# A change to a kernel

A Trainium2 kernel in raw Bass. Each change is traced through the code before it is run; then its result is given, and at the end why.

## The inputs

From the reference program:

~~~python
kernel_name = 'mk_early_fusion_embed_d1_tok_img768_r4_368948'
~~~

The reference program's inputs, by name, type and shape:

~~~text
x: float32 [4, 3, 224, 224]
x_txt: int32 [4, 512]
L0_tok_W: float32 [192, 768]
L0_tok_b: float32 [192]
L0_txt_basin_coords: float32 [32000, 64]
L0_txt_proj_w: float32 [192, 64]
L0_txt_norm_w: float32 [192]
L0_attn_time_decay: float32 [192]
L0_attn_time_first: float32 [192]
L0_attn_time_mix_k: float32 [1, 1, 192]
L0_attn_time_mix_v: float32 [1, 1, 192]
L0_attn_time_mix_r: float32 [1, 1, 192]
L0_attn_Wk: float32 [192, 192]
L0_attn_Wv: float32 [192, 192]
L0_attn_Wr: float32 [192, 192]
L0_attn_Wo: float32 [192, 192]
L0_ffn_Wg: float32 [192, 8]
L0_ffn_W1: float32 [8, 192, 384]
L0_ffn_b1: float32 [8, 384]
L0_ffn_W2: float32 [8, 384, 192]
L0_ffn_b2: float32 [8, 192]
~~~

## The kernel

This version passes the check below. Parts that the changes do not touch are left out, as marked.

~~~python
import concourse.bass as bass
from concourse import mybir
from contextlib import ExitStack
B, CH, HW, PATCH = 4, 3, 224, 16
D, PD, BASIN, VOCAB = 192, CH * PATCH * PATCH, 64, 32000
NP_, NT = (HW // PATCH) ** 2, 512
T = NP_ + NT
E, H = 8, 384
DA, DB = 128, D - 128
PAIR = 2
ROUNDS = B // PAIR
KP, KH, MOVE = PD // 128, H // 128, T // 2
TILES = [(0, NP_ // 2), (NP_ // 2, NP_ // 2)] + [(NP_ + 128 * j, 128) for j in range(NT // 128)]
NTILE = len(TILES)
NIMG = NP_ // 2
K = 2
EXP_TILES = -(-PAIR * T // 128)
SLOT_TILES = (K * PAIR * T + E * 127) // 128
SLOTS = SLOT_TILES * ROUNDS * 128
EPS, LN_EPS, RMS_EPS, MAXNORM = 1e-15, 1e-5, 1e-8, 1.0 - 0.004
ZMAX = 1.0 - 1e-7
def build(nc, xp, tokw, tokb, ids, basin, projt, normw, chan, attwa, attwb,
          w1a, w1b, w2, b2, wga, wgb, out, slot_x, slot_y):
    fp32, i32, u32 = mybir.dt.float32, mybir.dt.int32, mybir.dt.uint32
    ALU, ACT, AX = mybir.AluOpType, mybir.ActivationFunctionType, mybir.AxisListType
    ctx = ExitStack()
    with ctx:
        def sb(name, shape, dt=fp32):
            return ctx.enter_context(nc.sbuf_tensor(name, shape, dt))
        def sem(name):
            return ctx.enter_context(nc.semaphore(name))
        ident = sb("ident", [128, 128])
        ones = sb("ones", [128, 1])
        eiota = sb("eiota", [128, E])
        tokw_s = sb("tokw_s", [128, KP, D])
        tokb_s = sb("tokb_s", [128, D])
        normw_s = sb("normw_s", [128, D])
        projt_s = sb("projt_s", [BASIN, D])
        chan_s = sb("chan_s", [128, 5, 2])
        unmix = sb("unmix", [128, 5, 2])
        attwa_s = sb("attwa_s", [128, 4, D])
# ... lines 42 to 58 left out
        rin = sb("rin", [128, PAIR * 4])
        carry, carryp = sb("carry", [1, 1]), sb("carryp", [1, 2])
        h = sb("h", [128, B * NTILE, D])
        nrm2 = sb("nrm2", [128, PAIR * NTILE, D])
# ... lines 63 to 65 left out
        x3 = sb("x3", [128, 3, T + 1])
        xm = sb("xm", [128, 3, 3, T])
        zb = sb("zb", [128, 2, T])
        kvr = sb("kvr", [128, 3, 3, T])
        kvrf = kvr[:].rearrange("p m l t -> p (m l t)")
        NPX = KP * PAIR * NP_
        xsq, xp_s = (kvrf[:, n * NPX:(n + 1) * NPX].rearrange("p (k c) -> p k c", k=KP) for n in range(2))
        osc = sb("osc", [128, T + 1])
        psc = sb("psc", [128, T + 1])
        qsc = sb("qsc", [128, T + 1])
        dif = sb("dif", [128, 4, T])
        ex = sb("ex", [128, 4, T])
        exf = ex[:].rearrange("p s t -> p (s t)")
        emb = exf[:, 0:PAIR * 4 * D].rearrange("p (j d) -> p j d", d=D)
        rowt = exf[0:BASIN, PAIR * 4 * D:PAIR * 4 * (D + 128)].rearrange("p (j n) -> p j n", n=128)
        nrm = exf[:, 0:PAIR * NTILE * D].rearrange("p (n d) -> p n d", d=D)
        bv = sb("bv", [128, T])
        num = sb("num", [128, T])
        scr, scra = num[:, 0:D], num[:, D:2 * D]
        nu2 = sb("nu2", [128, T])
        den = sb("den", [128, T])
        ys = kvr[:, 0]
        na, nb, gatet = xm[:, 0, 0:PAIR, :], xm[0:DB, 1, 0:PAIR, :], xm[0:E, 2, 0:PAIR, :]
        sc = sb("sc", [128, PAIR * NTILE, E])
        m8 = sb("m8", [128, PAIR * NTILE, 8])
        i8 = sb("i8", [128, PAIR * NTILE, 8], u32)
        ixf = sb("ixf", [128, PAIR * NTILE, 2])
        pr = sb("pr", [128, 4, PAIR * NTILE])
        oh = sb("oh", [128, K, E, PAIR * NTILE])
        ohw = sb("ohw", [128, K, E, PAIR * NTILE])
        gate = sb("gate", [128, PAIR * NTILE, E])
        vmask = sb("vmask", [128, PAIR * NTILE])
        before = sb("before", [128, 128])
# ... lines 99 to 113 left out
        posg = sb("posg", [128, ROUNDS, K * PAIR * NTILE], u32)
        diff = dif[:].rearrange("p s t -> p (s t)")
        def pair_of(start, width):
            return [diff[:, start + n * width:start + (n + 1) * width] for n in range(2)]
        xin, hid, xta, xtb, hidt, yo = (pair_of(a, w) for a, w in
                                        ((0, D), (384, H), (1152, 128), (1408, 128), (1664, H), (2432, D)))
        NYG = K * PAIR * NTILE
        yg = [f[:, 0:NYG * D].rearrange("p (n d) -> p n d", d=D)
              for f in (xm[:].rearrange("p m l t -> p (m l t)"), kvrf)]
        NZ = SLOT_TILES * ROUNDS // 4
        zeros = xm[:].rearrange("p m l t -> p (m l t)")[:, 0:NZ * D]
        bank = [ctx.enter_context(nc.psum_tensor(f"bank{n}", [128, 512], fp32)) for n in range(8)]
        ids_in, emb_w_in, att_w_in, ffn_w_in = sem("ids_in"), sem("emb_w_in"), sem("att_w_in"), sem("ffn_w_in")
        xp_in, rows_in, out_done = sem("xp_in"), sem("rows_in"), sem("out_done")
        pool_c, vec_c, idc_ready = sem("pool_c"), sem("vec_c"), sem("idc_ready")
        vec = sem("vec")
        xsq_ready, img_mm, img_sb, img_S = sem("xsq_ready"), sem("img_mm"), sem("img_sb"), sem("img_S")
        a_act, a_vec = sem("a_act"), sem("a_vec")
        rowr_ready, rowt_mm, rowt_ready = sem("rowr_ready"), sem("rowt_mm"), sem("rowt_ready")
        emb_mm, emb_sb, ss_ready, rms_ready = sem("emb_mm"), sem("emb_sb"), sem("ss_ready"), sem("rms_ready")
        var_ready, std_ready, nrm_ready = sem("var_ready"), sem("std_ready"), sem("nrm_ready")
        tr_mm, tr_done = sem("tr_mm"), sem("tr_done")
        z_ready, z_used, xm_ready, kvr_mm, kvr_ready = (sem("z_ready"), sem("z_used"), sem("xm_ready"),
                                                        sem("kvr_mm"), sem("kvr_ready"))
        dif_ready, clip_ready, ex_ready, t2_ready, ys_ready = (sem("dif_ready"), sem("clip_ready"),
                                                               sem("ex_ready"), sem("t2_ready"), sem("ys_ready"))
        o_mm, o_added = sem("o_mm"), sem("o_added")
        gate_mm, gap_ready, e2_ready, gate_ready = sem("gate_mm"), sem("gap_ready"), sem("e2_ready"), sem("gate_ready")
        gt_mm, gt_ready, bias_mm, bias_added = sem("gt_mm"), sem("gt_ready"), sem("bias_mm"), sem("bias_added")
        zeros_set, zeros_in, mask_ready, rank_mm = sem("zeros_set"), sem("zeros_in"), sem("mask_ready"), sem("rank_mm")
        pos_ready, scattered, emap_ready = sem("pos_ready"), sem("scattered"), sem("emap_ready")
        x_in = [sem("x_in0"), sem("x_in1")]
        y_out = [sem("y_out0"), sem("y_out1")]
        xt_mm, xt_ready, up_mm, hid_ready = sem("xt_mm"), sem("xt_ready"), sem("up_mm"), sem("hid_ready")
        ht_mm, ht_ready, down_mm, yo_ready = sem("ht_mm"), sem("ht_ready"), sem("down_mm"), sem("yo_ready")
        y_added = sem("y_added")
        posg_ready, gathered, h_final = sem("posg_ready"), [sem("gathered0"), sem("gathered1")], sem("h_final")
        IMG_T = [(b * NTILE + t, b * NP_ + t * NIMG) for b in range(PAIR) for t in range(2)]
        TXT_T = [b * NTILE + 2 + j for b in range(PAIR) for j in range(4)]
        ALL_T = [(b, t, *TILES[t]) for b in range(PAIR) for t in range(NTILE)]
        TRG = [(b, t0, t1, TILES[t0][0], sum(TILES[t][1] for t in range(t0, t1)))
               for b in range(PAIR) for t0, t1 in ((0, 4), (4, 6))]
        LN = 2
        NG = 2 * len(TRG)
        NKVR = 3 * 3 * 2
        NSLOT = ROUNDS * SLOT_TILES
        NALL = PAIR * NTILE
        VEC = 107
        block = ctx.enter_context(nc.Block())
        def hr(i, g, p):
            return h[0:p, bass.ds(i * NALL + g, 1), :].rearrange("p o d -> p (o d)")
        def cleared(n):
            return slot_x[n * NZ * 128:(n + 1) * NZ * 128, :].rearrange("(p j) d -> p (j d)", p=128)
        @block.sync
        def _(sp):
            sp.dma_start(ids_s[:], ids).then_inc(ids_in, 16)
            for dst, src in ((tokw_s, tokw), (tokb_s, tokb.partition_broadcast(128)),
                             (normw_s, normw.partition_broadcast(128)), (projt_s, projt)):
                sp.dma_start(dst[:], src).then_inc(emb_w_in, 16)
            for dst, src in ((chan_s, chan), (attwa_s, attwa), (attwb_s, attwb)):
                sp.dma_start(dst[:], src).then_inc(att_w_in, 16)
            for dst, src in ((w1a_s, w1a), (w1b_s, w1b), (w2_s, w2), (b2_s, b2), (wga_s, wga), (wgb_s, wgb)):
                sp.dma_start(dst[:], src).then_inc(ffn_w_in, 16)
            sp.wait_ge(zeros_set, 1)
            for n in range(3):
                sp.dma_start(cleared(n), zeros).then_inc(zeros_in, 16)
            def load(s, par):
                sp.dma_start(xin[par], slot_x[bass.ds(s * 128, 128), :]).then_inc(x_in[par], 16)
            def store(s, par):
                sp.wait_ge(yo_ready, s + 1)
                sp.dma_start(slot_y[bass.ds(s * 128, 128), :], yo[par]).then_inc(y_out[par], 16)
            sp.wait_ge(scattered, 16 + 16 * NYG)
            sp.wait_ge(ys_ready, ROUNDS * 3)
            load(0, 0)
            load(1, 1)
# ... lines 189 to 191 left out
            def rows_and_answers(lo, hi):
                with sp.Fori(lo // 2, hi // 2) as q:
                    for par in range(2):
                        s = q * 2 + par
                        sp.wait_ge(xt_mm, s - 1)
                        load(s, par)
                        store(s - 4, par)
# ... lines 199 to 203 left out
            with sp.Fori(0, ROUNDS) as i:
                sp.wait_ge(h_final, i + 1)
                for b in range(PAIR):
                    for kind in (slice(0, 2), slice(2, NTILE)):
                        t0, p = TILES[kind][0]
                        n = len(TILES[kind])
                        dst = out[bass.ds(i * PAIR + b, 1), t0:t0 + n * p, :].rearrange("o (t p) d -> p (o t) d", p=p)
                        sp.dma_start(dst, h[0:p, bass.ds(i * NALL + b * NTILE + kind.start, n), :]).then_inc(out_done, 16)
            sp.wait_ge(out_done, 16 * 2 * PAIR * ROUNDS)
        @block.gpsimd
        def _(pool):
            nc.gpsimd.memset(ones[:], 1.0).then_inc(pool_c, 1)
            nc.gpsimd.memset(ident[:], 0.0).then_inc(pool_c, 1)
            nc.gpsimd.iota(eiota[:], [[1, E]], base=0, channel_multiplier=0,
                           allow_small_or_imprecise_dtypes=True).then_inc(pool_c, 1)
            pool.wait_ge(pool_c, 3)
            nc.gpsimd.affine_select(out=ident[:], in_=ident[:], compare_op=ALU.not_equal, fill=1.0, base=0,
                                    pattern=[[-1, 128]], channel_multiplier=1).then_inc(pool_c, 1)
            nc.gpsimd.memset(zeros, 0.0).then_inc(zeros_set, 1)
            pool.wait_ge(idc_ready, 1)
            for j in range(B * 4):
                nc.gpsimd.indirect_dma_start(
                    out=rows[:, j, :], out_offset=None, in_=basin,
                    in_offset=bass.IndirectOffsetOnAxis(ap=idc[:, j:j + 1], axis=0)).then_inc(rows_in, 16)
            pool.wait_ge(zeros_set, 1)
            pool.dma_start(cleared(3), zeros).then_inc(scattered, 16)
            nc.gpsimd.memset(all1[:], 1.0).then_inc(pool_c, 1)
            nc.gpsimd.memset(vmask[:], 1.0).then_inc(pool_c, 1)
            nc.gpsimd.iota(thr[:], [[128, EXP_TILES]], base=0, channel_multiplier=0,
                           allow_small_or_imprecise_dtypes=True).then_inc(pool_c, 1)
            nc.gpsimd.iota(siota[:], [[1, SLOT_TILES]], base=0, channel_multiplier=0,
                           allow_small_or_imprecise_dtypes=True).then_inc(pool_c, 1)
            pool.wait_ge(pool_c, 8)
            nc.gpsimd.affine_select(out=before[:], in_=all1[:], compare_op=ALU.is_gt, fill=0.0, base=0,
                                    pattern=[[1, 128]], channel_multiplier=-1).then_inc(pool_c, 1)
            for b in range(PAIR):
                cols = vmask[:, b * NTILE:b * NTILE + 2]
                nc.gpsimd.affine_select(out=cols, in_=cols, compare_op=ALU.is_gt, fill=0.0, base=NIMG,
                                        pattern=[[0, 2]], channel_multiplier=-1).then_inc(pool_c, 1)
            with pool.Fori(0, ROUNDS) as i:
                for l in range(3):
                    g = i * 3 + l
                    pool.wait_ge(dif_ready, g + 1)
                    nc.gpsimd.tensor_tensor(carryp[:, 0:1], ones[0:1, :], ones[0:1, :], op=ALU.mult)
                    for s in range(2):
                        nc.gpsimd.tensor_scalar(dif[:, 2 + s, :], dif[:, s, :], 3e38, 0.0, op0=ALU.min, op1=ALU.max)\
                            .then_inc(clip_ready, 1)
                    for s in range(2):
                        nc.gpsimd.tensor_scalar(dif[:, s, :], dif[:, s, :], 0.0, -3e38, op0=ALU.min, op1=ALU.max)\
                            .then_inc(clip_ready, 1)
                    pool.wait_ge(ex_ready, g * 4 + 4)
                    nc.gpsimd.tensor_tensor(nu2[:], ex[:, 3, :], kvr[:, 1, l, :], op=ALU.mult).then_inc(t2_ready, 1)
                pool.wait_ge(zeros_in, 16 * 3)
                pool.wait_ge(scattered, 16)
                pool.wait_ge(pos_ready, i + 1)
                nc.gpsimd.tensor_tensor(carryp[:, 1:2], ones[0:1, :], ones[0:1, :], op=ALU.mult)
                for n, (b, t, off, p) in enumerate(ALL_T):
                    for k in range(K):
                        c = k * NALL + n
                        nc.gpsimd.indirect_dma_start(
                            out=slot_x, out_offset=bass.IndirectOffsetOnAxis(ap=pos[0:p, c:c + 1], axis=0),
                            in_=nrm2[0:p, n, :], in_offset=None).then_inc(scattered, 16)
            for i in range(ROUNDS):
                pool.wait_ge(posg_ready, 1)
                for par in range(2):
                    pool.wait_ge(y_out[par], 16 * SLOT_TILES // 2 * (i + 1))
                for n, (b, t, off, p) in enumerate(ALL_T):
                    for k in range(K):
                        c = k * NALL + n
                        nc.gpsimd.indirect_dma_start(
                            out=yg[i][0:p, c, :], out_offset=None, in_=slot_y[0:(i + 1) * SLOT_TILES * 128, :],
                            in_offset=bass.IndirectOffsetOnAxis(ap=posg[0:p, i, c:c + 1], axis=0))\
                            .then_inc(gathered[i], 16)
        @block.scalar
        def _(act):
            with act.Fori(0, ROUNDS) as i:
# ... lines 280 to 294 left out
                act.wait_ge(a_vec, i * 4 + 3)
                nc.scalar.activation(st[:, 10, :], st[:, 9, :], ACT.Tanh, scale=0.5).then_inc(a_act, 1)
                for q in range(4):
                    act.wait_ge(a_vec, i * 4 + 4)
# ... lines 299 to 304 left out
                for g in range(2):
                    act.wait_ge(rowt_mm, i * 2 + g + 1)
                    nc.scalar.activation(rowt[:, 4 * g:4 * g + 4, :], bank[2 + g][0:BASIN, :].rearrange(
                        "p (j n) -> p j n", j=4), ACT.Copy).then_inc(rowt_ready, 1)
                for j in range(PAIR * 4):
                    act.wait_ge(emb_sb, i * 4 + j // 2 + 1)
# ... lines 311 to 314 left out
                act.wait_ge(ss_ready, (i + 1) * PAIR * 4)
                nc.scalar.activation(rin[:], ss[:], ACT.Sqrt, scale=1.0 / D, bias=eps_s[:, 1:2]).then_inc(rms_ready, 1)
                def layer_norm(n, dst):
                    act.wait_ge(var_ready, i * LN + n + 1)
                    nc.scalar.activation(rstd[:], mv[:, :, 1], ACT.Sqrt, bias=eps_s[:, 0:1]).then_inc(std_ready, 1)
                    for g in range(NG):
                        act.wait_ge(tr_mm, (i * LN + n) * NG + g + 1)
                        b, _, _, c0, cn = TRG[g // 2]
                        src = bank[g][0:DA if g % 2 == 0 else DB, 0:cn]
                        nc.scalar.activation(dst(b, g % 2, c0, cn), src, ACT.Copy).then_inc(tr_done, 1)
                layer_norm(0, lambda b, part, c0, cn:
                           x3[:, b, 1 + c0:1 + c0 + cn] if part == 0 else
                           x3[DB * b:DB * b + DB, 2, 1 + c0:1 + c0 + cn])
                act.wait_ge(tr_done, (i * LN + 1) * NG)
                act.wait_ge(att_w_in, 16 * 3)
                for m in range(3):
                    for l in range(3):
                        n = m * 3 + l
                        act.wait_ge(vec_c, 3)
                        if n >= 2:
                            act.wait_ge(xm_ready, i * 9 + n - 1)
                        nc.scalar.activation(zb[:, n % 2, :], x3[:, l, 0:T], ACT.Copy,
                                             scale=unmix[:, 2 + m, l // 2:l // 2 + 1]).then_inc(z_ready, 1)
                for n in range(NKVR):
                    m, l, half = n // 6, n // 2 % 3, n % 2
                    act.wait_ge(kvr_mm, i * NKVR + n + 1)
                    nc.scalar.activation(kvr[:, m, l, half * MOVE:half * MOVE + MOVE], bank[n % 8][:, 0:MOVE],
                                         ACT.Exp if m == 2 else ACT.Copy,
                                         scale=-1.0 if m == 2 else 1.0).then_inc(kvr_ready, 1)
                for l in range(3):
                    g = i * 3 + l
                    for s, (src, sign) in enumerate(((2, -1.0), (3, -1.0), (0, 1.0), (1, 1.0))):
                        act.wait_ge(clip_ready, g * 4 + s + 1)
                        nc.scalar.activation(ex[:, EXI[s], :], dif[:, src, :], ACT.Exp, scale=sign).then_inc(ex_ready, 1)
                layer_norm(1, lambda b, part, c0, cn: (na if part == 0 else nb)[:, b, c0:c0 + cn])
                act.wait_ge(gap_ready, i + 1)
                nc.scalar.activation(pr[:, 1, :], pr[:, 0, :], ACT.Exp).then_inc(e2_ready, 1)
                for g in range(len(TRG)):
                    act.wait_ge(gt_mm, i * len(TRG) + g + 1)
                    b, _, _, c0, cn = TRG[g]
                    nc.scalar.activation(gatet[:, b, c0:c0 + cn], bank[g][0:E, 0:cn], ACT.Copy).then_inc(gt_ready, 1)
            def gelu(s, par, first=False):
                act.wait_ge(up_mm, s + 1)
                if not first:
                    act.wait_ge(ht_mm, s - 1)
                nc.scalar.activation(hid[par], bank[2 + par][:, 0:H], ACT.Gelu).then_inc(hid_ready, 1)
            def answer(s, par, first=False):
                act.wait_ge(down_mm, s + 1)
                if not first:
                    act.wait_ge(y_out[par], y_stored(s, par))
                nc.scalar.activation(yo[par], bank[6 + par][:, 0:D], ACT.Copy).then_inc(yo_ready, 1)
            def y_stored(s, par):
                return s * 8 - 8 * par
# ... lines 368 to 381 left out
        def _(pe):
            pe.wait_ge(pool_c, 4)
            pe.wait_ge(emb_w_in, 16 * 4)
            with pe.Fori(0, ROUNDS) as i:
                pe.wait_ge(xp_in, 16 * i + 16)
                pe.wait_ge(xsq_ready, i + 1)
                for q in range(4):
# ... lines 389 to 396 left out
                    for k in range(KP):
                        last = nc.tensor.matmul(bank[q % 2][0:NIMG, D:D + 1], xsq[:, k, c0:c0 + NIMG], ones[:],
                                                start=(k == 0), stop=(k == KP - 1))
                    last.then_inc(img_mm, 1)
# ... lines 401 to 411 left out
                def transposes(n):
                    for g in range(NG):
                        b, t0, t1, c0, _ = TRG[g // 2]
                        f0, fn = (0, DA) if g % 2 == 0 else (DA, DB)
                        for t in range(t0, t1):
                            if g % 2 == 0:
                                pe.wait_ge(nrm_ready, (i * LN + n) * NALL + b * NTILE + t + 1)
                            off, p = TILES[t]
                            last = nc.tensor.transpose(bank[g][0:fn, off - c0:off - c0 + p],
                                                       (nrm, nrm2)[n][0:p, b * NTILE + t, f0:f0 + fn], ident[0:p, 0:p])
                        last.then_inc(tr_mm, 1)
                transposes(0)
                pe.wait_ge(att_w_in, 16 * 3)
                for n in range(NKVR):
                    m, l, half = n // 6, n // 2 % 3, n % 2
                    pe.wait_ge(xm_ready, i * 9 + 3 * m + 3)
                    if n >= 8:
                        pe.wait_ge(kvr_ready, i * NKVR + n - 7)
                    cols = slice(half * MOVE, half * MOVE + MOVE)
                    outs = [(l, 0, DA, 0)] if l < 2 else [(b, DA, D, DB * b) for b in range(PAIR)]
                    for b, o0, o1, at in outs:
                        dst = bank[n % 8][at:at + o1 - o0, 0:MOVE]
                        nc.tensor.matmul(dst, attwa_s[:, m, o0:o1], xm[:, m, b, cols], start=True, stop=False)
                        last = nc.tensor.matmul(dst, attwb_s[DB * b:DB * b + DB, m, o0:o1],
                                                xm[DB * b:DB * b + DB, m, 2, cols], start=False, stop=True)
                    last.then_inc(kvr_mm, 1)
                for n, (b, t, off, p) in enumerate(ALL_T):
                    pe.wait_ge(ys_ready, i * 3 + 3)
                    if n >= 8:
                        pe.wait_ge(o_added, i * NALL + n - 7)
                    dst = bank[n % 8][0:p, 0:D]
                    nc.tensor.matmul(dst, ys[:, b, off:off + p], attwa_s[:, 3, :], start=True, stop=False)
                    nc.tensor.matmul(dst, ys[DB * b:DB * b + DB, 2, off:off + p], attwb_s[DB * b:DB * b + DB, 3, :],
                                     start=False, stop=True).then_inc(o_mm, 1)
                transposes(1)
                pe.wait_ge(tr_done, (i + 1) * LN * NG)
                pe.wait_ge(ffn_w_in, 16 * 6)
                for n, (b, t, off, p) in enumerate(ALL_T):
                    dst = bank[7][0:p, E * n:E * n + E]
                    nc.tensor.matmul(dst, na[:, b, off:off + p], wga_s[:], start=True, stop=False)
                    last = nc.tensor.matmul(dst, nb[:, b, off:off + p], wgb_s[:], start=False, stop=True)
                last.then_inc(gate_mm, 1)
                pe.wait_ge(mask_ready, i + 1)
# ... lines 455 to 458 left out
                pe.wait_ge(gate_ready, i + 1)
                for g in range(len(TRG)):
                    b, t0, t1, c0, _ = TRG[g]
                    for t in range(t0, t1):
# ... lines 463 to 465 left out
                    last.then_inc(gt_mm, 1)
                pe.wait_ge(gt_ready, (i + 1) * len(TRG))
                for n, (b, t, off, p) in enumerate(ALL_T):
                    if n >= 3:
                        pe.wait_ge(bias_added, i * NALL + n - 2)
                    nc.tensor.matmul(bank[4 + n % 3][0:p, 0:D], gatet[:, b, off:off + p], b2_s[:],
                                     start=True, stop=True).then_inc(bias_mm, 1)
            def transpose_x(s, par, first=False):
                pe.wait_ge(x_in[par], s * 8 + 16 - 8 * par)
                if not first:
                    pe.wait_ge(xt_ready, s - 1)
                nc.tensor.transpose(bank[par][:, 0:128], xin[par][:, 0:DA], ident[:])
                nc.tensor.transpose(bank[par][0:DB, 128:256], xin[par][:, DA:D], ident[:]).then_inc(xt_mm, 1)
            def up(s, par, e, first=False):
                pe.wait_ge(xt_ready, s + 1)
                if not first:
                    pe.wait_ge(hid_ready, s - 1)
                dst = bank[2 + par][:, 0:H]
                nc.tensor.matmul(dst, xta[par], w1a_s[:, bass.ds(e, 1), :].rearrange("p o n -> p (o n)"),
                                 start=True, stop=False)
                nc.tensor.matmul(dst, xtb[par][0:DB + 1, :], w1b_s[:, bass.ds(e, 1), :].rearrange("p o n -> p (o n)"),
                                 start=False, stop=True).then_inc(up_mm, 1)
            def transpose_h(s, par, first=False):
                pe.wait_ge(hid_ready, s + 1)
                if not first:
                    pe.wait_ge(ht_ready, s - 1)
                for j in range(KH):
                    last = nc.tensor.transpose(bank[4 + par][:, 128 * j:128 * j + 128],
                                               hid[par][:, 128 * j:128 * j + 128], ident[:])
                last.then_inc(ht_mm, 1)
            def down(s, par, e, first=False):
                pe.wait_ge(ht_ready, s + 1)
                if not first:
                    pe.wait_ge(yo_ready, s - 1)
                for j in range(KH):
                    last = nc.tensor.matmul(bank[6 + par][:, 0:D], hidt[par][:, 128 * j:128 * j + 128],
                                            w2_s[:, bass.ds(e, 1), j, :].rearrange("p o n -> p (o n)"),
                                            start=(j == 0), stop=(j == KH - 1))
                last.then_inc(down_mm, 1)
            def expert(s):
                return pe.value_load(emap[0:1, bass.ds(s, 1)], min_val=0, max_val=E - 1)
            def slot_tile(s, par, first_down=False, first_x=False, first=False, next_x=True):
                up(s, par, expert(s), first=first)
                if next_x:
                    transpose_x(s + 1, 1 - par, first=first_x)
                down(s - 1, 1 - par, expert(s - 1), first=first_down)
                transpose_h(s, par, first=first)
# ... lines 513 to 525 left out
        def _(dve):
            V = nc.vector
            V.memset(x3[:, :, 0:1], 0.0)
            V.memset(slot0[:], 0.0)
            V.memset(osc[:, 0:1], -1e38).then_inc(o_mm, 1)
            V.memset(psc[:, 0:1], 0.0)
            V.memset(qsc[:, 0:1], 0.0)
# ... lines 533 to 540 left out
            dve.wait_ge(vec, 2)
            V.tensor_scalar(idc[:], idf[:, 1, :], 0.0, float(VOCAB - 1), op0=ALU.max, op1=ALU.min).then_inc(idc_ready, 1)
            dve.wait_ge(emb_w_in, 16 * 4)
            V.tensor_tensor_reduce(out=scr, in0=tokb_s[:], in1=tokb_s[:], scale=1.0, scalar=0.0,
# ... lines 545 to 547 left out
            dve.wait_ge(att_w_in, 16 * 3)
            V.tensor_scalar(unmix[:], chan_s[:], -1.0, 1.0, op0=ALU.mult, op1=ALU.add).then_inc(vec_c, 1)
            dve.wait_ge(vec_c, 3)
            dve.wait_ge(pool_c, 11)
            PRE = 3
            with dve.Fori(0, ROUNDS) as i:
                steps = [0]
                def link(ins, alone=False):
                    steps[0] += 1
                    ins.then_inc(vec, 1)
                    dve.wait_ge(vec, i * VEC + PRE + steps[0])
                    if alone:
                        V.memset(carry[:], 0.0)
# ... lines 561 to 571 left out
                def row(n):
                    return st[:, n, :]
# ... lines 574 to 627 left out
                link(V.reciprocal(row(22), row(21)))
                link(V.tensor_scalar(row(22), row(22), MAXNORM, 1.0, op0=ALU.mult, op1=ALU.min))
                for q in range(4):
                    g = IMG_T[q][0]
                    V.tensor_scalar(hr(i, g, NIMG), hr(i, g, NIMG), st[:, 22, q:q + 1], None, op0=ALU.mult)
                dve.wait_ge(rms_ready, i + 1)
                link(V.reciprocal(rin[:], rin[:]))
                for j, g in enumerate(TXT_T):
                    last = V.scalar_tensor_tensor(hr(i, g, 128), emb[:, j, :], rin[:, j:j + 1], normw_s[:],
                                                  op0=ALU.mult, op1=ALU.mult)
                link(last, alone=True)
                def layer_norm(n):
                    for g, (b, t, off, p) in enumerate(ALL_T):
                        last = V.bn_stats(bn[0:p, g, :], hr(i, g, p))
                    link(last, alone=True)
                    for g, (b, t, off, p) in enumerate(ALL_T):
                        last = V.bn_aggr(mv[0:p, g, :], bn[0:p, g, :])
                    last.then_inc(var_ready, 1)
                    dve.wait_ge(std_ready, i * LN + n + 1)
                    link(V.reciprocal(rstd[:], rstd[:]))
                    for g, (b, t, off, p) in enumerate(ALL_T):
                        V.tensor_scalar((nrm, nrm2)[n][0:p, g, :], hr(i, g, p), mv[0:p, g, 0:1], rstd[0:p, g:g + 1],
                                        op0=ALU.subtract, op1=ALU.mult).then_inc(nrm_ready, 1)
                layer_norm(0)
                dve.wait_ge(scattered, 16)
                dve.wait_ge(zeros_in, 16 * 3)
                dve.wait_ge(tr_done, (i * LN + 1) * NG)
                for m in range(3):
                    for l in range(3):
                        n = m * 3 + l
                        dve.wait_ge(z_ready, i * 9 + n + 1)
                        V.scalar_tensor_tensor(xm[:, m, l, :], x3[:, l, 1:T + 1], chan_s[:, 2 + m, l // 2:l // 2 + 1],
                                               zb[:, n % 2, :], op0=ALU.mult, op1=ALU.add).then_inc(xm_ready, 1)
                for l in range(3):
                    g = i * 3 + l
                    k, v, er = (kvr[:, m, l, :] for m in range(3))
                    w, u = chan_s[:, 0, l // 2:l // 2 + 1], chan_s[:, 1, l // 2:l // 2 + 1]
                    dve.wait_ge(kvr_ready, i * NKVR + 2 * l + 2)
                    link(V.tensor_tensor_scan(osc[:, 1:T + 1], w.to_broadcast([128, T]), k, -1e38,
                                              op0=ALU.add, op1=ALU.max))
                    V.scalar_tensor_tensor(dif[:, 0, :], osc[:, 0:T], w, k, op0=ALU.add, op1=ALU.subtract)
                    V.scalar_tensor_tensor(dif[:, 1, :], k, u, osc[:, 0:T], op0=ALU.add, op1=ALU.subtract)\
                        .then_inc(dif_ready, 1)
                    dve.wait_ge(kvr_ready, i * NKVR + 6 + 2 * l + 2)
                    dve.wait_ge(ex_ready, g * 4 + 1)
                    link(V.tensor_tensor(bv[:], ex[:, 0, :], v, op=ALU.mult))
                    dve.wait_ge(ex_ready, g * 4 + 3)
                    V.tensor_tensor_scan(psc[:, 1:T + 1], ex[:, 2, :], bv[:], 0.0, op0=ALU.mult, op1=ALU.add)
                    link(V.tensor_tensor_scan(qsc[:, 1:T + 1], ex[:, 2, :], ex[:, 0, :], 0.0, op0=ALU.mult, op1=ALU.add))
                    V.tensor_tensor(num[:], ex[:, 1, :], psc[:, 0:T], op=ALU.mult)
                    link(V.tensor_tensor(den[:], ex[:, 1, :], qsc[:, 0:T], op=ALU.mult))
                    dve.wait_ge(ex_ready, g * 4 + 4)
                    link(V.tensor_tensor(den[:], den[:], ex[:, 3, :], op=ALU.add))
                    dve.wait_ge(kvr_ready, i * NKVR + 12 + 2 * l + 2)
                    link(V.scalar_tensor_tensor(den[:], er, 1.0, den[:], op0=ALU.add, op1=ALU.mult))
                    dve.wait_ge(t2_ready, g + 1)
                    link(V.tensor_tensor(num[:], num[:], nu2[:], op=ALU.add))
                    link(V.reciprocal(den[:], den[:]))
                    V.tensor_tensor(ys[:, l, :], num[:], den[:], op=ALU.mult).then_inc(ys_ready, 1)
                for n, (b, t, off, p) in enumerate(ALL_T):
                    dve.wait_ge(o_mm, i * NALL + n + 2)
                    V.tensor_tensor(hr(i, n, p), bank[n % 8][0:p, 0:D], hr(i, n, p), op=ALU.add).then_inc(o_added, 1)
                dve.wait_ge(o_added, (i + 1) * NALL)
                dve.wait_ge(scattered, i * 16 * NYG + 16)
                V.memset(carry[:], 0.0)
                layer_norm(1)
                dve.wait_ge(gate_mm, i + 1)
                for b in range(PAIR):
                    for p, t0, t1 in ((NIMG, 0, 2), (128, 2, NTILE)):
                        n0, n1 = b * NTILE + t0, b * NTILE + t1
                        last = V.tensor_copy(sc[0:p, n0:n1, :], bank[7][0:p, E * n0:E * n1].rearrange(
                            "p (n e) -> p n e", e=E))
                link(last, alone=True)
                for n in range(NALL):
                    last = V.max(m8[:, n, :], sc[:, n, :])
                link(last, alone=True)
                for n in range(NALL):
                    last = V.max_index(i8[:, n, :], m8[:, n, :], sc[:, n, :])
                V.tensor_tensor(pr[:, 0, :], m8[:, :, 1], m8[:, :, 0], op=ALU.subtract).then_inc(gap_ready, 1)
                link(last)
                link(V.tensor_copy(ixf[:], i8[:, :, 0:2]))
# ... lines 709 to 726 left out
                def flat(ap):
                    return ap.rearrange("p e n -> p (e n)")
                total, sums, slot, prod = (cnt[:, n] for n in range(4))
                link(V.tensor_copy(flat(total), bank[7][:, E * NALL:2 * E * NALL]))
                link(V.tensor_tensor_scan(flat(sums), ones[:].to_broadcast([128, E * NALL]), flat(total), 0.0,
                                          op0=ALU.mult, op1=ALU.add))
                link(V.tensor_tensor(sums, sums, total, op=ALU.subtract))
                link(V.tensor_reduce(per_e[:, 0, :], total, axis=AX.X, op=ALU.add))
                over_s = [128, E, EXP_TILES]
                link(V.tensor_tensor(over[:], per_e[:, 0, :].rearrange("p (e o) -> p e o", o=1).to_broadcast(over_s),
                                     thr[:].rearrange("p (o j) -> p o j", o=1).to_broadcast(over_s), op=ALU.is_gt))
                link(V.tensor_reduce(per_e[:, 1, :], over[:], axis=AX.X, op=ALU.add))
                link(V.tensor_tensor_scan(per_e[:, 2, :], ones[:].to_broadcast([128, E]), per_e[:, 1, :], 0.0,
                                          op0=ALU.mult, op1=ALU.add))
                link(V.tensor_tensor(per_e[:, 3, :], per_e[:, 2, :], per_e[:, 1, :], op=ALU.subtract))
                link(V.scalar_tensor_tensor(per_e[:, 4, :], per_e[:, 3, :], 128.0, sums[:, :, 0],
                                            op0=ALU.mult, op1=ALU.subtract))
# ... lines 744 to 758 left out
                link(V.tensor_scalar_add(slot0[:], slot0[:], float(SLOT_TILES * 128)))
                for n, (b, t, off, p) in enumerate(ALL_T):
                    dve.wait_ge(bias_mm, i * NALL + n + 1)
                    V.tensor_tensor(hr(i, n, p), bank[4 + n % 3][0:p, 0:D], hr(i, n, p), op=ALU.add)\
# ... lines 763 to 768 left out
            def x_out(s, par, first=False):
                dve.wait_ge(xt_mm, s + 1)
                if not first:
                    dve.wait_ge(up_mm, s - 1)
                V.tensor_copy(xta[par], bank[par][:, 0:128])
                V.tensor_copy(xtb[par][0:DB, :], bank[par][0:DB, 128:256]).then_inc(xt_ready, 1)
            def h_out(s, par, first=False):
                dve.wait_ge(ht_mm, s + 1)
                if not first:
                    dve.wait_ge(down_mm, s - 1)
                V.tensor_copy(hidt[par], bank[4 + par][:, 0:H]).then_inc(ht_ready, 1)
# ... lines 780 to 791 left out
            h_out(NSLOT - 1, 1)
            for i in range(ROUNDS):
                dve.wait_ge(gathered[i], 16 * NYG)
                for k in range(K):
                    if k:
                        dve.wait_ge(y_added, i * K * NALL + NALL)
                    for n, (b, t, off, p) in enumerate(ALL_T):
                        g = i * NALL + n
                        V.scalar_tensor_tensor(h[0:p, g, :], yg[i][0:p, k * NALL + n, :], prob_all[0:p, i, k, n:n + 1],
                                               h[0:p, g, :], op0=ALU.mult, op1=ALU.add).then_inc(y_added, 1)
                dve.wait_ge(y_added, (i + 1) * K * NALL)
                V.memset(carry[:], 0.0).then_inc(h_final, 1)
EXI = (0, 1, 2, 3)
_INS = [("xp", (128, KP, B * NP_)), ("tokw", (128, KP, D)), ("tokb", (D,)), ("ids", (128, B * 4)),
        ("basin", (VOCAB, BASIN)), ("projt", (BASIN, D)), ("normw", (D,)), ("chan", (128, 5, 2)),
        ("attwa", (128, 4, D)), ("attwb", (128, 4, D)), ("w1a", (DA, E, H)), ("w1b", (DB + 1, E, H)),
        ("w2", (128, E, KH, D)), ("b2", (E, D)), ("wga", (DA, E)), ("wgb", (DB, E))]
def kernel(x, x_txt, L0_tok_W, L0_tok_b, L0_txt_basin_coords, L0_txt_proj_w, L0_txt_norm_w,
           L0_attn_time_decay, L0_attn_time_first, L0_attn_time_mix_k, L0_attn_time_mix_v, L0_attn_time_mix_r,
           L0_attn_Wk, L0_attn_Wv, L0_attn_Wr, L0_attn_Wo,
           L0_ffn_Wg, L0_ffn_W1, L0_ffn_b1, L0_ffn_W2, L0_ffn_b2):
    import numpy as np
    import concourse.bacc as bacc
    from concourse.bass_utils import run_bass_kernel_spmd
    side = HW // PATCH
# ... lines 817 to 838 left out
    for name, shape in _INS:
# ... lines 840 to 842 left out
        args.append(nc.dram_tensor(name, a.shape, mybir.dt.from_np(a.dtype), kind="ExternalInput").ap())
    args.append(nc.dram_tensor("out", (B, T, D), mybir.dt.float32, kind="ExternalOutput").ap())
    for name in ("slot_x", "slot_y"):
        args.append(nc.dram_tensor(name, (SLOTS, D), mybir.dt.float32, kind="Internal").ap())
# ... lines 847 to 850 left out
~~~

## The check

Each version is built for the chip and then run in the instruction-level simulator with its race detector on. The run must end, and the outputs must be finite and agree with the reference within bounds. A version can fail by a data race, a semaphore race, a deadlock, NaN or inf, wrong values, a read of memory that it has not written, or a refusal by the build. The simulator fills memory that was never written with NaN and refuses most reads of bytes that still belong to an earlier tile.

## Change 1, to the kernel above

~~~diff
--- before.py
+++ after.py
@@ -79,10 +79,13 @@
         emb = exf[:, 0:PAIR * 4 * D].rearrange("p (j d) -> p j d", d=D)
         rowt = exf[0:BASIN, PAIR * 4 * D:PAIR * 4 * (D + 128)].rearrange("p (j n) -> p j n", n=128)
         nrm = exf[:, 0:PAIR * NTILE * D].rearrange("p (n d) -> p n d", d=D)
+        exl = [[ex[:, s, :] for s in range(4)],
+               [xm[:, 0, 0, :], xm[:, 0, 1, :], xm[:, 0, 2, :], zb[:, 0, :]]]
         bv = sb("bv", [128, T])
         num = sb("num", [128, T])
         scr, scra = num[:, 0:D], num[:, D:2 * D]
-        nu2 = sb("nu2", [128, T])
+        nu2_s = sb("nu2_s", [128, T])
+        nu2 = [nu2_s[:], zb[:, 1, :]]
         den = sb("den", [128, T])
         ys = kvr[:, 0]
         na, nb, gatet = xm[:, 0, 0:PAIR, :], xm[0:DB, 1, 0:PAIR, :], xm[0:E, 2, 0:PAIR, :]
@@ -135,7 +138,7 @@
         tr_mm, tr_done = sem("tr_mm"), sem("tr_done")
         z_ready, z_used, xm_ready, kvr_mm, kvr_ready = (sem("z_ready"), sem("z_used"), sem("xm_ready"),
                                                         sem("kvr_mm"), sem("kvr_ready"))
-        dif_ready, clip_ready, ex_ready, t2_ready, ys_ready = (sem("dif_ready"), sem("clip_ready"),
+        dif_ready, relu_ready, ex_ready, t2_ready, ys_ready = (sem("dif_ready"), sem("relu_ready"),
                                                                sem("ex_ready"), sem("t2_ready"), sem("ys_ready"))
         o_mm, o_added = sem("o_mm"), sem("o_added")
         gate_mm, gap_ready, e2_ready, gate_ready = sem("gate_mm"), sem("gap_ready"), sem("e2_ready"), sem("gate_ready")
@@ -155,7 +158,8 @@
                for b in range(PAIR) for t0, t1 in ((0, 4), (4, 6))]
         LN = 2
         NG = 2 * len(TRG)
-        NKVR = 3 * 3 * 2
+        KVR = [(0, 0), (0, 1), (1, 0), (2, 0), (0, 2), (1, 1), (2, 1), (1, 2), (2, 2)]
+        NKVR = len(KVR) * 2
         NSLOT = ROUNDS * SLOT_TILES
         NALL = PAIR * NTILE
         VEC = 107
@@ -243,16 +247,9 @@
             with pool.Fori(0, ROUNDS) as i:
                 for l in range(3):
                     g = i * 3 + l
-                    pool.wait_ge(dif_ready, g + 1)
-                    nc.gpsimd.tensor_tensor(carryp[:, 0:1], ones[0:1, :], ones[0:1, :], op=ALU.mult)
-                    for s in range(2):
-                        nc.gpsimd.tensor_scalar(dif[:, 2 + s, :], dif[:, s, :], 3e38, 0.0, op0=ALU.min, op1=ALU.max)\
-                            .then_inc(clip_ready, 1)
-                    for s in range(2):
-                        nc.gpsimd.tensor_scalar(dif[:, s, :], dif[:, s, :], 0.0, -3e38, op0=ALU.min, op1=ALU.max)\
-                            .then_inc(clip_ready, 1)
+                    pool.wait_ge(kvr_ready, i * NKVR + 2 * KVR.index((1, l)) + 2)
                     pool.wait_ge(ex_ready, g * 4 + 4)
-                    nc.gpsimd.tensor_tensor(nu2[:], ex[:, 3, :], kvr[:, 1, l, :], op=ALU.mult).then_inc(t2_ready, 1)
+                    nc.gpsimd.tensor_tensor(nu2[l % 2], exl[l % 2][3], kvr[:, 1, l, :], op=ALU.mult).then_inc(t2_ready, 1)
                 pool.wait_ge(zeros_in, 16 * 3)
                 pool.wait_ge(scattered, 16)
                 pool.wait_ge(pos_ready, i + 1)
@@ -335,17 +332,35 @@
                             act.wait_ge(xm_ready, i * 9 + n - 1)
                         nc.scalar.activation(zb[:, n % 2, :], x3[:, l, 0:T], ACT.Copy,
                                              scale=unmix[:, 2 + m, l // 2:l // 2 + 1]).then_inc(z_ready, 1)
-                for n in range(NKVR):
-                    m, l, half = n // 6, n // 2 % 3, n % 2
-                    act.wait_ge(kvr_mm, i * NKVR + n + 1)
-                    nc.scalar.activation(kvr[:, m, l, half * MOVE:half * MOVE + MOVE], bank[n % 8][:, 0:MOVE],
-                                         ACT.Exp if m == 2 else ACT.Copy,
-                                         scale=-1.0 if m == 2 else 1.0).then_inc(kvr_ready, 1)
-                for l in range(3):
+                def evacuate(first, last):
+                    for n in range(2 * first, 2 * last):
+                        m, l = KVR[n // 2]
+                        half = n % 2 * MOVE
+                        act.wait_ge(kvr_mm, i * NKVR + n + 1)
+                        nc.scalar.activation(kvr[:, m, l, half:half + MOVE], bank[n % 8][:, 0:MOVE],
+                                             ACT.Exp if m == 2 else ACT.Copy,
+                                             scale=-1.0 if m == 2 else 1.0).then_inc(kvr_ready, 1)
+                def exponentials(l):
                     g = i * 3 + l
-                    for s, (src, sign) in enumerate(((2, -1.0), (3, -1.0), (0, 1.0), (1, 1.0))):
-                        act.wait_ge(clip_ready, g * 4 + s + 1)
-                        nc.scalar.activation(ex[:, EXI[s], :], dif[:, src, :], ACT.Exp, scale=sign).then_inc(ex_ready, 1)
+                    for s, sign in ((0, 1.0), (2, -1.0), (1, -1.0), (3, 1.0)):
+                        dst = exl[l % 2][s]
+                        if (l, s) == (0, 0):
+                            act.wait_ge(dif_ready, g + 1)
+                        elif s == 0:
+                            act.wait_ge(dif_ready, g + 1)
+                            if l == 2:
+                                act.wait_ge(ys_ready, g - 1)
+                        n = g * 4 + (0, 2, 1, 3).index(s)
+                        nc.scalar.activation(dst, dif[:, 2 * (l % 2) + s % 2, :], ACT.Relu, scale=sign)\
+                            .then_inc(relu_ready, 1)
+                        act.wait_ge(relu_ready, n + 1)
+                        nc.scalar.activation(dst, dst, ACT.Exp, scale=-1.0).then_inc(ex_ready, 1)
+                evacuate(0, 2)
+                exponentials(0)
+                evacuate(2, 5)
+                exponentials(1)
+                evacuate(5, 9)
+                exponentials(2)
                 layer_norm(1, lambda b, part, c0, cn: (na if part == 0 else nb)[:, b, c0:c0 + cn])
                 act.wait_ge(gap_ready, i + 1)
                 nc.scalar.activation(pr[:, 1, :], pr[:, 0, :], ACT.Exp).then_inc(e2_ready, 1)
@@ -423,7 +438,7 @@
                 transposes(0)
                 pe.wait_ge(att_w_in, 16 * 3)
                 for n in range(NKVR):
-                    m, l, half = n // 6, n // 2 % 3, n % 2
+                    (m, l), half = KVR[n // 2], n % 2
                     pe.wait_ge(xm_ready, i * 9 + 3 * m + 3)
                     if n >= 8:
                         pe.wait_ge(kvr_ready, i * NKVR + n - 7)
@@ -658,32 +673,45 @@
                         dve.wait_ge(z_ready, i * 9 + n + 1)
                         V.scalar_tensor_tensor(xm[:, m, l, :], x3[:, l, 1:T + 1], chan_s[:, 2 + m, l // 2:l // 2 + 1],
                                                zb[:, n % 2, :], op0=ALU.mult, op1=ALU.add).then_inc(xm_ready, 1)
-                for l in range(3):
-                    g = i * 3 + l
-                    k, v, er = (kvr[:, m, l, :] for m in range(3))
-                    w, u = chan_s[:, 0, l // 2:l // 2 + 1], chan_s[:, 1, l // 2:l // 2 + 1]
-                    dve.wait_ge(kvr_ready, i * NKVR + 2 * l + 2)
+                def got(m, l):
+                    dve.wait_ge(kvr_ready, i * NKVR + 2 * KVR.index((m, l)) + 2)
+                def differences(l):
+                    k, w, u = kvr[:, 0, l, :], chan_s[:, 0, l // 2:l // 2 + 1], chan_s[:, 1, l // 2:l // 2 + 1]
+                    got(0, l)
+                    if l:
+                        dve.wait_ge(dif_ready, i * 3 + l)
                     link(V.tensor_tensor_scan(osc[:, 1:T + 1], w.to_broadcast([128, T]), k, -1e38,
                                               op0=ALU.add, op1=ALU.max))
-                    V.scalar_tensor_tensor(dif[:, 0, :], osc[:, 0:T], w, k, op0=ALU.add, op1=ALU.subtract)
-                    V.scalar_tensor_tensor(dif[:, 1, :], k, u, osc[:, 0:T], op0=ALU.add, op1=ALU.subtract)\
+                    V.scalar_tensor_tensor(dif[:, 2 * (l % 2), :], osc[:, 0:T], w, k, op0=ALU.add, op1=ALU.subtract)
+                    V.scalar_tensor_tensor(dif[:, 2 * (l % 2) + 1, :], k, u, osc[:, 0:T], op0=ALU.add, op1=ALU.subtract)\
                         .then_inc(dif_ready, 1)
-                    dve.wait_ge(kvr_ready, i * NKVR + 6 + 2 * l + 2)
+                def sums(l):
+                    g, (wkv, old, decay, now) = i * 3 + l, exl[l % 2]
+                    got(1, l)
+                    if l:
+                        dve.wait_ge(ys_ready, g)
                     dve.wait_ge(ex_ready, g * 4 + 1)
-                    link(V.tensor_tensor(bv[:], ex[:, 0, :], v, op=ALU.mult))
+                    link(V.tensor_tensor(bv[:], wkv, kvr[:, 1, l, :], op=ALU.mult))
+                    dve.wait_ge(ex_ready, g * 4 + 2)
+                    V.tensor_tensor_scan(psc[:, 1:T + 1], decay, bv[:], 0.0, op0=ALU.mult, op1=ALU.add)
+                    link(V.tensor_tensor_scan(qsc[:, 1:T + 1], decay, wkv, 0.0, op0=ALU.mult, op1=ALU.add))
                     dve.wait_ge(ex_ready, g * 4 + 3)
-                    V.tensor_tensor_scan(psc[:, 1:T + 1], ex[:, 2, :], bv[:], 0.0, op0=ALU.mult, op1=ALU.add)
-                    link(V.tensor_tensor_scan(qsc[:, 1:T + 1], ex[:, 2, :], ex[:, 0, :], 0.0, op0=ALU.mult, op1=ALU.add))
-                    V.tensor_tensor(num[:], ex[:, 1, :], psc[:, 0:T], op=ALU.mult)
-                    link(V.tensor_tensor(den[:], ex[:, 1, :], qsc[:, 0:T], op=ALU.mult))
+                    V.tensor_tensor(num[:], old, psc[:, 0:T], op=ALU.mult)
+                    link(V.tensor_tensor(den[:], old, qsc[:, 0:T], op=ALU.mult))
                     dve.wait_ge(ex_ready, g * 4 + 4)
-                    link(V.tensor_tensor(den[:], den[:], ex[:, 3, :], op=ALU.add))
-                    dve.wait_ge(kvr_ready, i * NKVR + 12 + 2 * l + 2)
-                    link(V.scalar_tensor_tensor(den[:], er, 1.0, den[:], op0=ALU.add, op1=ALU.mult))
+                    link(V.tensor_tensor(den[:], den[:], now, op=ALU.add))
+                    got(2, l)
+                    link(V.scalar_tensor_tensor(den[:], kvr[:, 2, l, :], 1.0, den[:], op0=ALU.add, op1=ALU.mult))
                     dve.wait_ge(t2_ready, g + 1)
-                    link(V.tensor_tensor(num[:], num[:], nu2[:], op=ALU.add))
+                    link(V.tensor_tensor(num[:], num[:], nu2[l % 2], op=ALU.add))
                     link(V.reciprocal(den[:], den[:]))
                     V.tensor_tensor(ys[:, l, :], num[:], den[:], op=ALU.mult).then_inc(ys_ready, 1)
+                differences(0)
+                differences(1)
+                sums(0)
+                differences(2)
+                sums(1)
+                sums(2)
                 for n, (b, t, off, p) in enumerate(ALL_T):
                     dve.wait_ge(o_mm, i * NALL + n + 2)
                     V.tensor_tensor(hr(i, n, p), bank[n % 8][0:p, 0:D], hr(i, n, p), op=ALU.add).then_inc(o_added, 1)
@@ -801,7 +829,6 @@
                                                h[0:p, g, :], op0=ALU.mult, op1=ALU.add).then_inc(y_added, 1)
                 dve.wait_ge(y_added, (i + 1) * K * NALL)
                 V.memset(carry[:], 0.0).then_inc(h_final, 1)
-EXI = (0, 1, 2, 3)
 _INS = [("xp", (128, KP, B * NP_)), ("tokw", (128, KP, D)), ("tokb", (D,)), ("ids", (128, B * 4)),
         ("basin", (VOCAB, BASIN)), ("projt", (BASIN, D)), ("normw", (D,)), ("chan", (128, 5, 2)),
         ("attwa", (128, 4, D)), ("attwb", (128, 4, D)), ("w1a", (DA, E, H)), ("w1b", (DB + 1, E, H)),
~~~

### Trace

1. Hunks in order.
- Buffers: `exl[0]` is the four `ex` slots. `exl[1]` is `xm[:, 0, 0..2]` plus `zb[:, 0]`. `nu2` becomes `nu2_s` and `zb[:, 1]`.
- Semaphores: `clip_ready` becomes `relu_ready`.
- `KVR` reorders nine (m, l) products; `NKVR` stays 18.
- Pool: the clips, their `dif_ready` wait and the `carryp[:, 0:1]` op go; a `kvr_ready` wait comes in.
- ACT: evacuation is split 0-2, 2-5, 5-9, with Relu and an in-place Exp per slot between.
- PE: takes (m, l) from `KVR`.
- DVE: `differences` and `sums` are separated and interleaved, with `dif` double-buffered by `l % 2`.
- `EXI` is removed.

2. Does `exl[1]` overwrite `xm[:, 0]` while PE reads it? The m=0 products are `KVR` indices 0, 1 and 4, so n = 0 to 3 and 8, 9. `evacuate(2, 5)` waits `kvr_mm` up to i*18+10 before `exponentials(1)`. T is 708, and each slot is exactly [128, 708]. The PE completes matmuls in order, so the reads are over.

3. `zb[:, 0]` was last read by DVE making `xm`. Index 3 is (2, 0), and PE waits `xm_ready` i*9+9 before it; ACT has seen that product through `kvr_mm`. Pool's write to `zb[:, 1]` waits on `ex_ready` from `exponentials(1)`, which follows. In the next round ACT writes `zb` only after DVE's `var_ready`, behind `sums(1)`. `na` is written after `tr_mm`, which depends on `nrm2`, made after all sums. These aliases are ordered.

4. Double buffer of `dif`: `differences(2)` rewrites slots 0 and 1. It stands after `sums(0)`, which waits `ex_ready` 4 in round 0, so all four Relu reads of l=0 are over. `differences(0)` of the next round comes after `sums(2)`, and slots 2 and 3 are released by `sums(1)`. `osc` is rewritten in `differences(1)` after `dif_ready` 1 and in `differences(2)` after 2.

5. Reuse of `exl[0]` for l=2: ACT waits `ys_ready` g-1, with g=2 that is 1, so `sums(0)` has finished. Pool's read of slot 3 precedes `t2_ready` 1, which `sums(0)` waited on. `nu2[0]` for l=2 is written after `ex_ready` 12, also behind `ys_ready` 1. `bv`, `psc`, `num` and `den` are guarded by `ys_ready` g.

6. Counters on ACT: the order of s is 0, 2, 1, 3, and `(0, 2, 1, 3).index(s)` gives 0, 1, 2, 3. `relu_ready` runs 1 to 12 in round 0, 13 to 24 in round 1. DVE takes `wkv` at +1, `decay` at +2, `old` at +3, `now` at +4, matching that order. The Exp waits for its own Relu before reading the slot in place.

7. Could this cycle? ACT evacuates n 0 to 3. DVE does differences 0 and 1 from `kvr_ready` 2 and 4. `exponentials(0)` needs `dif_ready` 1. `evacuate(2, 5)` reaches `kvr_ready` 10; PE n=9 needs only 2. `sums(0)` needs `kvr_ready` 6 and 8 and `t2_ready` 1, for which Pool needs 6 and `ex_ready` 4. `differences(2)` needs 10. `evacuate(5, 9)` needs PE n=17, which waits `kvr_ready` 10. `exponentials(2)` needs `dif_ready` 3 and `ys_ready` 1, both reachable. No cycle.

8. Count against `VEC = 107`: the old body had eight links per l (osc, bv, qsc, den, den, den, num, reciprocal). The new one has one in `differences` and seven in `sums`. Still eight. The later rebinding of `sums` to a `cnt` slice follows all calls, so the name causes no trouble.

9. Does each slot hold the same value as before? Call d0 and d1 the two differences.
- Old s=0: src 2 is max(d0, 0), scale -1: exp(-relu(d0)). New s=0, sign 1: Relu(d0), then Exp with scale -1. Equal.
- Old s=2: src 0 is min(d0, 0): exp(min(d0, 0)). New s=2, sign -1: exp(-relu(-d0)). Equal.
- Old s=1: src 3 is max(d1, 0), scale -1: exp(-relu(d1)). New s=1 has sign -1: exp(-relu(-d1)) = exp(min(d1, 0)). Different.
- Old s=3: src 1: exp(min(d1, 0)). New s=3 has sign 1.0: exp(-relu(d1)). Different.
So slots 1 and 3 are exchanged.

10. Do the consumers exchange them back? d1 is still `k + u - osc`. `wkv, old, decay, now = exl[l % 2]` makes `old` slot 1 and `now` slot 3. `old` still multiplies `psc` and `qsc`; `now` is still added to `den` and multiplies v on Pool. Nothing compensates. The correct old weight is exp(o - max(o, k+u)) = exp(-relu(d1)), which is now in `now`.

11. Take time 0. `osc[:, 0:1]` is -1e38, `psc[:, 0:1]` and `qsc[:, 0:1]` are 0. d1 = k + u + 1e38, about 1e38.
- slot 1, `old`: Relu(-1e38) = 0, exp(0) = 1.
- slot 3, `now`: Relu(1e38) = 1e38, exp(-1e38) = 0.
- `den` = 1 * 0 = 0, plus `now` 0, gives 0; times (er + 1) stays 0.
- `num` = 1 * 0 = 0, plus `nu2` = 0 * v = 0.
- `V.reciprocal(den)` of 0 gives inf, and `ys` = 0 * inf = NaN.
In the earlier version `now` was 1 and `old` 0 at this position, so `den` was positive.

12. Reach of the NaN: `ys[:, b, 0]` is an operand of the output product for tile 0, and DVE adds that bank into `h`. It covers every channel at t=0 of each image. `layer_norm(1)` carries it on to the gate. Part of the slot arithmetic between is left out, but the inf and NaN arise before it.

13. Operand legality: Relu and Exp in ACT read and write SBUF fp32; Pool touches only SBUF. Space is unchanged, `nu2_s` replacing `nu2`.

14. Weighing: the ordering of the new aliases, the counts and the progress of all engines hold on the printed lines. The exchanged signs for s=1 and s=3 are certain on every schedule. Later times would be wrong but finite; time 0 divides zero by zero, and this is met first, in `sums(0)` of round 0. The forecast is inf then NaN on the way.

Verdict before the run: it produces NaN or inf (chance of passing: 3 in 100).

### Result

The version produced NaN or inf.

~~~text
NonfiniteError: den has 128 nonfinite elements, 0.14124293785310735%
~~~

## Trying a fix

Steps 9 to 11 found this fault. The 128 nonfinite elements in `den` are one per partition, and the percentage is 1/708: one column, time 0. The repair must give `old` the sign 1.0 and `now` the sign -1.0.

~~~diff
--- before.py
+++ after.py
@@ -343,5 +343,5 @@
                 def exponentials(l):
                     g = i * 3 + l
-                    for s, sign in ((0, 1.0), (2, -1.0), (1, -1.0), (3, 1.0)):
+                    for s, sign in ((0, 1.0), (2, -1.0), (1, 1.0), (3, -1.0)):
                         dst = exl[l % 2][s]
                         if (l, s) == (0, 0):
~~~

At time 0 `old` becomes exp(-1e38) = 0 and `now` becomes exp(0) = 1, so `den` starts at 1 and stays positive. Later weights match the earlier clips. The slot order, semaphore counts and buffers are untouched. The remaining risk is a race hidden by the early stop, in the reuse of `xm`, `zb` or `kvr` across left-out lines; the printed waits appear to order them, so a pass is expected. Chance of passing: 92 in 100.

The patched version passed the check.

The pass confirms finite outputs within the bounds and shows no race or deadlock in the simulator; the patched version was not run on a chip. The patch cures the fault: two signs change, and no wait, buffer or overlap of the change is given up. The forecast's remark on `xm`, `zb` and `kvr` rested partly on left-out lines. The printed code shows no second place to mend.

## Why change 1 failed

The rule is arithmetic from the code: a maximum-shifted recurrence gives the old state the weight exp(-relu(d1)) and the current token exp(-relu(-d1)), with d1 = k + u - osc. Before the change `EXI` slot 1 took the positive clip with scale -1.0 and slot 3 the negative clip with scale 1.0. A chip would be harmed too (not run), since the wrong weights are in the program itself.

The trace in hindsight. Steps 9 to 11 decided it: the old source and scale pairs were matched to the new signs, the consumers were found unchanged, and the first token was followed to a zero `den`. Recounted, these hold: T = 196 + 512 = 708, eight links per l before and after, PE's n = 17 waiting for `kvr_ready` 10, and `ys_ready` 1 for g = 2. The NaN in `ys` (step 11) and its spread into `h` (step 12) were not observed, since the check stopped at `den`. The pass of the patched version supports the ordering and progress findings of steps 2 to 7 in the simulator only. Step 12 noted the left-out slot arithmetic but did not rest on it.

To carry over. When clips by min and max are replaced by Relu with a sign, write out each exponential before and after for every slot, match it to its consumer, and evaluate the first scan element, where the accumulator is 0 and only one weight keeps the denominator positive.
